# A change to a kernel

A Trainium2 kernel in raw Bass. Each change is traced through the code before it is run; then its result is given, and at the end why.

## The inputs

The reference program's inputs, by name, type and shape:

~~~text
x: float32 [50000, 64]
src: int32 [25000]
dst: int32 [25000]
edge_type_8: int32 [25000]
edge_weight: float32 [25000]
L0_gnn_W_msg: float32 [128, 64]
L0_gnn_b_msg: float32 [64]
L0_gnn_W_upd: float32 [128, 64]
L0_gnn_b_upd: float32 [64]
L1_gnn_W: float32 [64, 64]
L1_gnn_b: float32 [64]
L2_gnn_task_embedding: float32 [64]
L2_gnn_Wq: float32 [64, 64]
L2_gnn_bq: float32 [64]
L2_gnn_Wk: float32 [64, 64]
L2_gnn_bk: float32 [64]
L2_gnn_Wv: float32 [64, 64]
L2_gnn_bv: float32 [64]
L2_gnn_ek_tab: float32 [8, 64]
L2_gnn_ev_tab: float32 [8, 64]
L2_gnn_es_tab: float32 [8, 4]
L2_gnn_eg_tab: float32 [8, 4]
L2_gnn_Wo: float32 [64, 64]
L2_gnn_bo: float32 [64]
L2_gnn_ln1_g: float32 [64]
L2_gnn_ln1_b: float32 [64]
L2_gnn_W1: float32 [64, 128]
L2_gnn_b1: float32 [128]
L2_gnn_W2: float32 [128, 64]
L2_gnn_b2: float32 [64]
L2_gnn_ln2_g: float32 [64]
L2_gnn_ln2_b: float32 [64]
L2_gnn_Wf: float32 [64, 128]
L2_gnn_bf: float32 [128]
L3_gnn_t: float32 [1]
~~~

## The kernel

This version passes the check below. Parts that the changes do not touch are left out, as marked.

~~~python
import numpy as np
import concourse.bass as bass
from concourse import mybir
from contextlib import ExitStack
F32 = mybir.dt.float32
BF16 = mybir.dt.bfloat16
I32 = mybir.dt.int32
F16 = mybir.dt.float16
ALU = mybir.AluOpType
ACT = mybir.ActivationFunctionType
AX = mybir.AxisListType
P = 128
NODES, EDGES, C = 50000, 25000, 64
NH, HD, NET, FF = 4, 16, 8, 128
G = 28
J = 4
SUPER = -(-NODES // (P * G))
NP = SUPER * P * G
# ... lines 19 to 57 left out
def allocate(nc, ctx, net):
    def sb(name, shape, dt=F32):
        return ctx.enter_context(nc.sbuf_tensor(name, shape, dt))
    net.ident = sb("ident", [P, P])
    net.identb = sb("identb", [P, P], BF16)
    net.negidentb = sb("negidentb", [P, P], BF16)
    net.ones = sb("ones", [1, P])
    net.eps = sb("eps", [P, 1])
    net.w_ends = sb("w_ends", [P, P])
    net.b_msg = sb("b_msg", [P, C])
    net.w_upd = sb("w_upd", [P, C])
    net.w_lin = sb("w_lin", [P, P])
    net.wq = sb("wq", [P, C])
    net.wk = sb("wk", [C, C])
    net.wv = sb("wv", [C, CV])
    net.bq = sb("bq", [P, 1])
    net.tabs = sb("tabs", [3 * NET, C + 2 * CV], BF16)
    net.tab_k, net.tab_v, net.tab_l = net.tabs[:, 0:C], net.tabs[:, C:C + CV], net.tabs[:, C + CV:C + 2 * CV]
    net.head_sum = sb("head_sum", [P, CV])
    net.w_out = sb("w_out", [P, P])
    net.w1 = sb("w1", [P, FF])
    net.b1 = sb("b1", [FF, 1])
    net.w2 = sb("w2", [FF, C])
    net.norms = sb("norms", [P, 4, C])
    net.bias_parts = sb("bias_parts", [3, 4, J, C], BF16)
    net.ones3 = sb("ones3", [3, P], BF16)
    net.dst_end = sb("dst_end", [P, TILES], I32)
def rows_of(table, chunk, rows):
    return table[0:NP, :].rearrange("(p n) c -> p n c", p=P)[:, bass.ds(chunk * rows, rows), :]
def prepare(nc, net):
    d = net.dram
    with ExitStack() as ctx:
# ... lines 90 to 164 left out
        loaded, rows_ready, turned_done, cols_ready, past_ready, spread_done, items_ready, stored = map(sem, names)
        parts = (slice(0, 512), slice(512, ITEMS))
        loads = [
# ... lines 168 to 171 left out
            (net.b_msg[:, :], d["L0_gnn_b_msg"][None, :].to_broadcast([P, C])),
# ... lines 173 to 178 left out
            (bk[:, :], d["L2_gnn_bk"][None, :].to_broadcast([NET, C])),
            (bv[:, :], d["L2_gnn_bv"][None, :].to_broadcast([NET, C])),
# ... lines 181 to 190 left out
            (net.norms[:, 0, :], d["L2_gnn_ln1_g"][None, :].to_broadcast([P, C])),
            (net.norms[:, 1, :], d["L2_gnn_ln1_b"][None, :].to_broadcast([P, C])),
            (net.norms[:, 2, :], d["L2_gnn_ln2_g"][None, :].to_broadcast([P, C])),
            (net.norms[:, 3, :], d["L2_gnn_ln2_b"][None, :].to_broadcast([P, C])),
        ]
        all_loaded = 16 * len(loads)
        with nc.Block() as block:
            @block.sync
            def _(sp):
# ... lines 200 to 208 left out
                sp.dma_start(net.dst_rows[0:1].unsqueeze(0), none[:, 0:1]).then_inc(stored, 16)
                sp.dma_start(net.dst_rows[1 + EP:4 + EP].unsqueeze(0), none[:, 0:3]).then_inc(stored, 16)
# ... lines 211 to 258 left out
            def _(v):
# ... lines 260 to 306 left out
                nc.vector.tensor_tensor(lots[:, :, LOT:2 * LOT], tile_in, tile_in[:, :, 0:1].to_broadcast([1, LOTS, LOT]), ALU.subtract)
# ... lines 308 to 356 left out
                for i in range(3):
# ... lines 358 to 360 left out
                    nc.vector.tensor_copy(repeated[i][:, :, :, :], row_parts[i][:, :, :].unsqueeze(2).to_broadcast([1, 4, J, C]))
# ... lines 362 to 368 left out
                nc.vector.tensor_copy(types[:, C + CV:2 * C + CV].rearrange("e (h d) -> e h d", d=HD),
                                      es[:, :].unsqueeze(2).to_broadcast([NET, NH, HD]))
# ... lines 371 to 380 left out
def first_norm(nc, net):
    with ExitStack() as ctx:
# ... lines 383 to 404 left out
        centred, squared, var_ready, rstd_ready, normed, turned, zt_ready, mm_done, src_out, dst_out, pe_turn = map(sem, names)
        LAST = SUPER - 1
        def at(t, d):
            return 2 * t + d, d % 2, t + d // 2
        def end_rows(b, which):
            return po[b][:, :, 0:2 * P].rearrange("p h (r e c) -> p r h e c", r=2, e=2)[:, :, :, which, :]
        def four(tile, i):
            return tile[:, i * J:(i + 1) * J, :].rearrange("p (r h) c -> p r h c", h=2)
        with nc.Block() as block:
            @block.sync
            def _(sp):
# ... lines 416 to 432 left out
                with sp.Fori(0, SUPER // 2 - 2) as t:
# ... lines 434 to 442 left out
                for s in range(2):
                    sp.wait_ge(stored_h[s], 16 * (SUPER // 2))
                    sp.wait_ge(stored_e[s], 32 * (SUPER // 2))
            @block.vector
            def _(v):
                def spread(x):
                    return x.unsqueeze(2).to_broadcast([P, G, C])
# ... lines 450 to 470 left out
                def from_dst(c, subs):
                    r, s, h = c
                    for i in subs:
# ... lines 474 to 476 left out
                        bias = net.b_msg[:, :].unsqueeze(1).unsqueeze(1).to_broadcast([P, 2, 2, C])
# ... lines 478 to 485 left out
                with v.Fori(0, SUPER // 2 - 1) as t:
# ... lines 487 to 491 left out
            def _(pe):
# ... lines 493 to 521 left out
                with pe.Fori(0, SUPER // 2 - 1) as t:
# ... lines 523 to 526 left out
            def _(act):
# ... lines 528 to 563 left out
                with act.Fori(0, SUPER // 2 - 1) as t:
# ... lines 565 to 569 left out
    _, at = nc.values_load_multi_w_load_instructions(row, engines=(nc.tensor.engine,), min_val=0, max_val=BLOCKS - 1,
                                                     skip_runtime_bounds_check_because="the plan is clamped where it is made")
    chunks = pe.value_load(plan[0:1, g * PLAN + CHUNK_AT:g * PLAN + CHUNK_AT + 1], min_val=1, max_val=CHUNKS)
    return at[0:LOT], [u.with_bounds(min_val=0, max_val=LOT - 1) for u in at[LOT:2 * LOT]], chunks
def edge_sums(nc, net, layer, sums):
# ... lines 575 to 577 left out
    with ExitStack() as ctx:
# ... lines 579 to 598 left out
        loaded, cleared, added, msg_ready, hot_ready, multiplied, placed, pe_turn = map(sem, names)
        n_loads = 6 if two else 5
        with nc.Block() as block:
# ... lines 602 to 611 left out
            def _(pool):
                pool.wait_ge(loaded, 16 * n_loads)
                def gather(c):
                    for j in range(J):
                        b = J * c + j
                        if two:
                            pool.indirect_dma_start(msg[:, b, 0:C], None, net.from_src[:, :],
                                                    bass.IndirectOffsetOnAxis(ap=src[:, b:b + 1], axis=0)).then_inc(gathered[c % AHEAD], 16)
                            pool.indirect_dma_start(near[c % 3][:, j, :], None, net.from_dst[:, :],
                                                    bass.IndirectOffsetOnAxis(ap=dst[:, b:b + 1], axis=0)).then_inc(gathered[c % AHEAD], 16)
                        else:
                            pool.indirect_dma_start(msg[:, b, :], None, net.h1d[:, :],
                                                    bass.IndirectOffsetOnAxis(ap=src[:, b:b + 1], axis=0)).then_inc(gathered[c % AHEAD], 16)
# ... lines 625 to 628 left out
                for c in range(CHUNKS + 2 if two else CHUNKS):
                    if c < CHUNKS:
                        if c >= AHEAD:
                            pool.wait_ge(added if two else msg_ready, c - AHEAD + 1)
                        gather(c)
# ... lines 634 to 649 left out
            def _(v):
# ... lines 651 to 658 left out
                def one_hots(g, s, start=False):
                    if not start:
                        v.wait_ge(multiplied, g - 1)
                    nc.vector.tensor_tensor(hot[s][:, :, :], lane[:, LOT * g:LOT * (g + 1)].unsqueeze(2).to_broadcast([P, LOT, P]),
                                            numbers[:, :].unsqueeze(1).to_broadcast([P, LOT, P]), ALU.is_equal).then_inc(hot_ready, 1)
# ... lines 664 to 697 left out
def attention_sums(nc, net):
    with ExitStack() as ctx:
# ... lines 700 to 728 left out
        pt, pg, pq, pk, pv, pl, pr = map(ps, (
# ... lines 730 to 736 left out
        (flags, turned, feat_ready, oht_ready, types_loaded, projected, qs_ready,
         prod_ready, starts_spread, values_done, logits, lm_ready, dm_ready, p_ready, r_ready,
         msg_done, scanned, back, out_ready, pool_turn, pe_turn) = map(sem, names)
        def rows_4(column, c):
            return column[bass.ds(c * CH, CH)].rearrange("(p j) -> p j", j=J)
        with nc.Block() as block:
            @block.sync
            def _(sp):
                def load(c, s):
# ... lines 746 to 749 left out
                    sp.dma_start(etype[s][:, :], net.etype[bass.ds(c * CH, CH)].unsqueeze(0).to_broadcast([T3, CH])).then_inc(loaded[s], 16)
# ... lines 751 to 765 left out
            def _(pool):
                def gather(t, s):
                    pool.wait_ge(loaded[s], 16 * 4 * (t + 1))
                    pool.wait_ge(turned, 2 * t + s + 1)
                    pool.sem_inc(pool_turn, 1)
                    for j in range(J):
                        for half, rows in enumerate((src[s][:, j:j + 1], dst[s][:, 1 + j:2 + j])):
                            pool.indirect_dma_start(ends[s][:, j, half * C:(half + 1) * C], None, net.h2[:, :],
                                                    bass.IndirectOffsetOnAxis(ap=rows, axis=0)).then_inc(gathered[s], 16)
                for s in range(2):
                    gather(0, s)
                with pool.Fori(0, LAST) as t:
                    for s in range(2):
                        gather(t + 1, s)
            @block.tensor
            def _(pe):
# ... lines 782 to 797 left out
                def project(t, s):
# ... lines 799 to 808 left out
                    for j in range(J):
                        last = nc.tensor.matmul(pg[0:CV, j:CH:J], fresh[s][:, j:j + 1].to_broadcast([P, CV]),
# ... lines 811 to 878 left out
            def _(v):
# ... lines 880 to 915 left out
                def divide(t, s):
# ... lines 917 to 924 left out
                    for j in range(J):
                        last = nc.vector.tensor_tensor(
                            out[s][:, j, :].rearrange("p (h d) -> p h d", d=HD),
                            sums_rows[:, j, 0:C].rearrange("p (h d) -> p h d", d=HD),
                            dsum[:, j, :].unsqueeze(2).to_broadcast([P, NH, HD]), ALU.mult)
                    last.then_inc(out_ready, 1)
                nc.vector.memset(scan[1][:, :], 0.0)
                nc.vector.memset(mx[1][:, :], 0.0)
                v.wait_ge(types_loaded, 16)
                types(0, 0, True)
                make_flags(0, 0)
                products(0, 0)
                types(0, 1, True)
                make_flags(0, 1)
                softmax(0, 0)
                sums(0, 0)
                products(0, 1)
                with v.Fori(0, LAST) as t:
                    for s in range(2):
                        types(t + 1, s)
                        make_flags(t + 1, s)
                        softmax(t + s, 1 - s)
                        sums(t + s, 1 - s)
                        products(t + 1, s)
                        divide(t, s)
                softmax(LAST, 1)
                sums(LAST, 1)
                divide(LAST, 0)
                divide(LAST, 1)
def node_update(nc, net, layer, sums=None):
    n = f"u{layer}_"
    TURNS = J if layer == 0 else J // 2
    aggw = C + 1 if layer == 0 else C
    hw = C + 1 if layer == 1 else C
    with ExitStack() as ctx:
        ctx.callback(nc.all_engine_barrier)
        def sb(name, shape, dt=F32):
            return ctx.enter_context(nc.sbuf_tensor(n + name, shape, dt))
        def ps(name):
            return ctx.enter_context(nc.psum_tensor(n + name, [P, 512], F32))
        def sem(name):
            return stage_semaphore(nc, ctx, n + name)
        X = [sb(f"x{s}", [P, G, C]) for s in range(2)]
        if layer == 2:
            A = [sb(f"a{s}", [P, G, C]) for s in range(2)]
        if layer == 1:
            HC = [sb(f"hc{s}", [P, G, C]) for s in range(2)]
            h_mean = [sb(f"h_mean{s}", [P, G]) for s in range(2)]
            meant, x_ready, hc_ready = map(sem, ("meant", "x_ready", "hc_ready"))
        Z = [sb(f"z{s}", [P, G, P if layer == 0 else hw]) for s in range(2)]
        if layer == 2:
            T = [sb(f"t{s}", [P, G, C]) for s in range(2)]
        H = [sb(f"h{s}", [P, G, C if layer == 1 else C + 1]) for s in range(2)]
        chains = 2 if layer == 2 else 1
        XC = [sb(f"xc{n}", [P, G, C]) if layer < 2 or n else None for n in range(chains)]
        SQ = [sb(f"sq{n}", [P, G, C]) for n in range(chains)]
        mean = [sb(f"mean{n}", [P, G]) for n in range(chains)]
        rstd = [sb(f"rstd{n}", [P, G]) for n in range(chains)]
        centred, squared, var_ready, rstd_ready = (
            [sem(f"{x}{n}") for n in range(chains)] for x in ("centred", "squared", "var_ready", "rstd_ready"))
        zt = [sb(f"zt{b}", [P, TURNS * P]) for b in range(2)]
        pt = [ps(f"pt{b}") for b in range(2)]
        po = [ps(f"po{b}") for b in range(2)]
        loaded = [sem(f"loaded{s}") for s in range(2)]
        stored_x = [sem(f"stored_x{s}") for s in range(2)]
        stored_h = [sem(f"stored_h{s}") for s in range(2)]
        names = ("z_ready", "turned", "zt_ready", "mm_done", "evacuated", "inputs_used", "normed", "pe_turn")
        (z_ready, turned, zt_ready, mm_done, evacuated, inputs_used, normed, pe_turn) = map(sem, names)
        if layer == 0:
            inv_count = [sb(f"inv_count{s}", [P, G]) for s in range(2)]
            dinv = [sb(f"dinv{s}", [P, G]) for s in range(2)]
            deg_ready, dinv_ready = map(sem, ("deg_ready", "dinv_ready"))
            earlier_lane = sb("earlier_lane", [P, P])
            all_lanes = sb("all_lanes", [P, P])
            edges_of = sb("edges_of", [P, TILES])
            upto = sb("upto", [P, TILES])
            ones_t = sb("ones_t", [P, TILES])
            has_edge = sb("has_edge", [P, TILES])
            in_tile, of_tile = ps("in_tile"), ps("of_tile")
            lanes_loaded, edges_copied, edges_summed = map(sem, ("lanes_loaded", "edges_copied", "edges_summed"))
        if layer == 2:
            Y = [sb(f"y{s}", [P, G, C]) for s in range(2)]
            TG = [sb(f"tg{s}", [P, G, C]) for s in range(2)]
            node_end = sb("node_end", [P, SUPER, G])
            ends_loaded = sem("ends_loaded")
            u = [sb(f"u{b}", [FF, 2, CH // 2]) for b in range(2)]
# ... lines 1011 to 1018 stand in the diff
        x_out = (net.x1, net.x2, net.out)[layer]
        h_out = (net.h1d, net.h2, net.term0)[layer]
        LAST = SUPER - 1
        in_loads = 2 if layer < 2 else 1
        h_stores = 2 if layer == 1 else 1
        def summed(number, columns=slice(0, C)):
            return sums[:, bass.ds(G * number, G), columns]
        def at(t, d):
            return 2 * t + d, d % 2, t + d // 2
        def attend_phase(j):
            return (2 * j[0] - 1, 1)
        def mlp_phase(j):
            return (2 * j[0] + 2, 0)
        FIRST_PHASE, LAST_PHASE = (0, 0), (2 * LAST + 1, 1)
        with nc.Block() as block:
            @block.sync
            def _(sp):
                def load(c):
                    number, s, _ = c
                    sp.dma_start(Z[s][:, :, 0:hw], rows_of(h_in, number, G)).then_inc(loaded[s], 16)
                    if layer < 2:
                        sp.dma_start(X[s][:, :, :], rows_of(x_in, number, G)).then_inc(loaded[s], 16)
                def load_x(c):
                    number, s, _ = c
                    sp.dma_start(X[s][:, :, :], rows_of(x_in, number, G)).then_inc(loaded_x[s], 16)
                def store_x(c, tile=None):
                    number, s, _ = c
                    rows = summed(number) if tile is None else tile[s][:, :, :]
                    sp.dma_start(rows_of(x_out, number, G), rows).then_inc(stored_x[s], 16)
                load(at(0, 0))
                load(at(0, 1))
                if layer == 0:
                    sp.dma_start(earlier_lane[:, :], net.dram["c_before"][:, :]).then_inc(lanes_loaded, 16)
                def store_h(c):
                    number, s, _ = c
                    sp.dma_start(rows_of(h_out, number, G), H[s][:, :, :]).then_inc(stored_h[s], 16)
                def store_hc(c):
                    number, s, _ = c
                    sp.wait_ge(hc_ready, number + 1)
                    sp.dma_start(rows_of(net.h2c, number, G), HC[s][:, :, :]).then_inc(stored_h[s], 16)
                if layer == 1:
                    def finish(c, hc=None):
                        if hc is not None:
                            store_hc(hc)
                        sp.wait_ge(x_ready, c[0] + 1)
                        store_x(c)
                        sp.wait_ge(normed, c[0] + 1)
                        store_h(c)
                    def step(c, after=None, before=None, hc=None):
                        sp.wait_ge(inputs_used, c[0] + 1)
                        if after is not None:
                            load(after)
                        if before is not None:
                            finish(before, hc)
                    step(at(0, 0), at(0, 2))
                    step(at(0, 1), at(0, 3), at(0, 0))
                    with sp.Fori(0, SUPER // 2 - 2) as t:
                        for d in (2, 3):
                            step(at(t, d), at(t, d + 2), at(t, d - 1), at(t, d - 2))
                    for d in (LAST - 1, LAST):
                        step(at(0, d), None, at(0, d - 1), at(0, d - 2))
                    finish(at(0, LAST), at(0, LAST - 1))
                    store_hc(at(0, LAST))
                elif layer == 0:
                    def step(c, after=None, before=None):
                        sp.wait_ge(inputs_used, c[0] + 1)
                        if after is not None:
                            load(after)
                        store_x(c)
                        if before is not None:
                            sp.wait_ge(normed, before[0] + 1)
                            store_h(before)
                    step(at(0, 0), at(0, 2))
                    step(at(0, 1), at(0, 3), at(0, 0))
                    with sp.Fori(0, SUPER // 2 - 2) as t:
                        for d in (2, 3):
                            step(at(t, d), at(t, d + 2), at(t, d - 1))
                    for d in (LAST - 1, LAST):
                        step(at(0, d), None, at(0, d - 1))
                    sp.wait_ge(normed, SUPER)
                    store_h(at(0, LAST))
                else:
                    load_x(at(0, 0))
                    load_x(at(0, 1))
                    sp.dma_start(node_end[:, :, :], net.node_end[0:NP].rearrange("(p n g) -> p n g", n=SUPER, p=P)).then_inc(ends_loaded, 16)
# ... lines 1104 to 1106 left out
                    def swap_x(t, d):
                        sp.wait_ge(tail_ready, at(t, d)[0] + 1)
# ... lines 1109 to 1112 left out
                    with sp.Fori(0, SUPER // 2 - 2) as t:
# ... lines 1114 to 1119 left out
                    for d in (LAST - 1, LAST):
                        sp.wait_ge(tail_ready, d + 1)
                        store_h(at(0, d))
                        store_x(at(0, d), X)
                for s in range(2):
                    sp.wait_ge(stored_x[s], 16 * (SUPER // 2))
                    sp.wait_ge(stored_h[s], 16 * h_stores * (SUPER // 2))
            @block.tensor
            def _(pe):
# ... lines 1129 to 1139 left out
                def set_bias(b, which):
                    nc.tensor.matmul(po[b][:, 0:J * C], net.ones3[:, :],
                                     net.bias_parts[:, which, :, :].rearrange("k j c -> k (j c)"), start=True, stop=False)
# ... lines 1143 to 1162 left out
                def mlp(c, phase):
                    number, s, _ = c
                    pe.wait_ge(t_ready, number + 1)
                    def up(i):
# ... lines 1167 to 1172 left out
                        last.then_inc(up_done, 1)
                    def down(i):
                        b = (phase[1] + i) % 2
                        pe.wait_ge(gelu_done, number * SUBS + i + 1)
# ... lines 1177 to 1184 left out
                    turn(T[s], phase, 0, False)
                    turn(T[s], phase, 1, False)
                    up(0)
                    for i in range(SUBS):
                        if i + 1 < SUBS:
                            up(i + 1)
                        if i + 2 < SUBS:
                            turn(T[s], phase, i + 2, False)
# ... lines 1193 to 1198 left out
                if layer < 2:
# ... lines 1200 to 1205 left out
                    for d in range(SUPER):
                        step(at(0, d), d == 0)
                else:
# ... lines 1209 to 1215 left out
                    with pe.Fori(0, SUPER // 2 - 1) as t:
# ... lines 1217 to 1221 left out
            def _(act):
# ... lines 1223 to 1228 left out
                def gelu(c, phase, i):
                    q, b = phase[0] * SUBS + i, (phase[1] + i) % 2
                    act.wait_ge(up_done, c[0] * SUBS + i + 1)
                    act.wait_ge(mm_done, q - 1)
                    nc.scalar.activation(u[b][:, :, :], pf[b][:, :, 0:CH // 2], ACT.Gelu, bias=net.b1[:, :]).then_inc(gelu_done, 1)
                def square_attended(c):
                    act.wait_ge(inputs_used, c[0] + 1)
                    nc.scalar.activation(SQ[0][:, :, :], T[c[1]][:, :, :], ACT.Square, scale=C ** -0.5).then_inc(squared[0], 1)
# ... lines 1237 to 1245 left out
                if layer < 2:
# ... lines 1247 to 1259 left out
                    with act.Fori(0, SUPER // 2 - 1) as t:
# ... lines 1261 to 1265 left out
                else:
# ... lines 1267 to 1297 left out
                    with act.Fori(0, SUPER // 2 - 2) as t:
# ... lines 1299 to 1306 left out
            def _(v):
                def spread(x):
                    return x.unsqueeze(2).to_broadcast([P, G, C])
                def channels(x):
                    return x.unsqueeze(1).to_broadcast([P, G, C])
# ... lines 1312 to 1327 left out
                def evacuate(c, phase, i, m):
# ... lines 1329 to 1338 left out
                    elif m == 0:
                        nc.vector.tensor_tensor(T[s][:, rows, :], got, Z[s][:, rows, :], ALU.add).then_inc(evacuated, 1)
                    else:
                        nc.vector.tensor_tensor(Y[s][:, rows, :], got, TG[s][:, rows, :], ALU.add).then_inc(evacuated, 1)
                def counts(c):
                    number, s, h = c
                    nc.vector.tensor_scalar(dinv[s][:, :], summed(number, slice(C, C + 1)).rearrange("p g c -> p (g c)"), 1.0, None, ALU.max)
                    v.drain()
                    nc.vector.reciprocal(inv_count[s][:, :], dinv[s][:, :]).then_inc(deg_ready, 1)
                def roots(c):
                    v.wait_ge(dinv_ready, c[0] + 1)
                    nc.vector.reciprocal(dinv[c[1]][:, :], dinv[c[1]][:, :])
                if layer < 2:
                    def norm_step(c, i):
                        number, s, h = c
                        if i == 0:
                            total(summed(number))
                            if layer == 0:
                                v.wait_ge(stored_h[s], 16 * h)
                                nc.vector.tensor_copy(H[s][:, :, C], dinv[s][:, :])
                        elif i == 1:
                            centre(summed(number))
                        elif i == 3:
                            variance(number)
                        elif i == 5:
                            if layer == 1:
                                v.wait_ge(stored_h[s], 16 * h_stores * h)
                            scale(H[s][:, :, 0:C], number, relu=True).then_inc(normed, 1)
                        elif i == 6 and layer == 1:
                            v.drain()
                            nc.vector.tensor_reduce(h_mean[s][:, :], H[s][:, :, :], AX.X, ALU.add)
                            v.drain()
                            nc.vector.tensor_scalar(h_mean[s][:, :], h_mean[s][:, :], 1.0 / C, None, ALU.mult).then_inc(meant, 1)
                    def step(c, before=None, after=None):
                        v.wait_ge(loaded[c[1]], 16 * in_loads * (c[2] + 1))
                        for i in range(SUBS):
                            evacuate(c, (c[0], c[1]), i, 0)
                            if before is not None:
                                norm_step(before, i)
                            if layer == 0 and after is not None and i == 4:
                                counts(after)
                            elif layer == 0 and after is not None and i == 6:
                                roots(after)
                        v.drain()
                        v.sem_inc(inputs_used, 1)
                    def last_edges():
                        v.wait_ge(edges_summed, 1)
                        nc.vector.tensor_tensor_scan(upto[:, :], ones_t[:, :], of_tile[:, 0:TILES], 0.0, ALU.mult, ALU.add)
                        nc.vector.tensor_scalar(has_edge[:, :], edges_of[:, :], 0.0, None, ALU.is_gt)
                        nc.vector.tensor_tensor(edges_of[:, :], edges_of[:, :], in_tile[:, 0:TILES], ALU.add)
                        v.drain()
                        nc.vector.tensor_tensor(upto[:, :], upto[:, :], of_tile[:, 0:TILES], ALU.subtract)
                        v.drain()
                        nc.vector.tensor_tensor(upto[:, :], upto[:, :], edges_of[:, :], ALU.add)
                        v.drain()
                        nc.vector.tensor_tensor(net.dst_end[:, :], upto[:, :], has_edge[:, :], ALU.mult)
                    if layer == 0:
                        nc.vector.memset(all_lanes[:, :], 1.0)
                        nc.vector.memset(ones_t[:, :], 1.0)
                        nc.vector.tensor_copy(edges_of[:, :], sums[:, 0:TILES, C])
                        v.drain()
                        v.sem_inc(edges_copied, 1)
                        counts(at(0, 0))
                        roots(at(0, 0))
                        last_edges()
                    step(at(0, 0), after=at(0, 1))
                    with v.Fori(0, SUPER // 2 - 1) as t:
                        for d in (1, 2):
                            step(at(t, d), at(t, d - 1), at(t, d + 1))
                    step(at(0, LAST), at(0, LAST - 1))
                    for i in range(SUBS):
                        norm_step(at(0, LAST), i)
                else:
                    def attend(c, phase, x=None, t=None, y=None):
                        for i in range(SUBS):
                            if c is not None:
                                if i == 0:
                                    v.wait_ge(loaded[c[1]], 16 * in_loads * (c[2] + 1))
                                evacuate(c, phase, i, 0)
                            if x is not None and i == 0:
                                v.wait_ge(stored_h[x[1]], 16 * x[2])
                                nc.vector.tensor_copy(H[x[1]][:, :, C:C + 1], node_end[:, bass.ds(x[0], 1), :].rearrange("p n g -> p g n"))
                                scale(H[x[1]][:, :, 0:C], 2 * x[0] + 1, 1, relu=True).then_inc(normed, 1)
                            elif t is not None and i == 1:
                                scale(T[t[1]][:, :, :], t[0], rows=T[t[1]][:, :, :]).then_inc(t_ready, 1)
                            elif y is not None and i == 2:
# ... lines 1425 to 1430 stand in the diff
                        v.drain()
                        if c is not None:
                            v.sem_inc(inputs_used, 1)
# ... lines 1434 to 1441 stand in the diff
                                    variance(t[0])
                            if y is not None:
                                xs, ys = X[y[1]][:, :, :], Y[y[1]][:, :, :]
                                if i == 0:
                                    scale(ys, 2 * y[0], 1)
                                elif i == 1:
                                    v.drain()
                                    nc.vector.tensor_tensor(ys, ys, channels(net.norms[:, 2, :]), ALU.mult)
                                elif i == 2:
                                    v.drain()
                                    v.wait_ge(loaded_x[y[1]], 16 * (y[2] + 1))
                                    nc.vector.tensor_tensor(xs, xs, ys, ALU.add)
                                elif i == 3:
                                    v.drain()
                                    total(xs, 1)
                                elif i == 4:
                                    centre(xs, 1)
                                elif i == 5:
                                    variance(2 * y[0] + 1, 1)
                        v.drain()
                        if c is not None:
                            total(Y[c[1]][:, :, :], 1)
                    v.wait_ge(ends_loaded, 16)
                    attend(at(0, 0), FIRST_PHASE)
                    mlp(None, None, t=at(0, 0))
                    attend(at(0, 1), attend_phase(at(0, 1)), t=at(0, 0))
                    mlp(at(0, 0), mlp_phase(at(0, 0)), t=at(0, 1))
                    attend(at(0, 2), attend_phase(at(0, 2)), None, at(0, 1), at(0, 0))
                    mlp(at(0, 1), mlp_phase(at(0, 1)), at(0, 2), at(0, 0))
                    attend(at(0, 3), attend_phase(at(0, 3)), at(0, 0), at(0, 2), at(0, 1))
                    mlp(at(0, 2), mlp_phase(at(0, 2)), at(0, 3), at(0, 1))
                    with v.Fori(0, SUPER // 2 - 2) as t:
                        for d in (4, 5):
                            attend(at(t, d), attend_phase(at(t, d)), at(t, d - 3), at(t, d - 1), at(t, d - 2))
                            mlp(at(t, d - 1), mlp_phase(at(t, d - 1)), at(t, d), at(t, d - 2))
                    attend(None, None, at(0, LAST - 2), at(0, LAST), at(0, LAST - 1))
                    mlp(at(0, LAST), LAST_PHASE, None, at(0, LAST - 1))
                    attend(None, None, at(0, LAST - 1), None, at(0, LAST))
                    mlp(None, None, None, at(0, LAST))
                    attend(None, None, at(0, LAST))
            @block.gpsimd
            def _(pool):
                if layer == 0:
                    with pool.Fori(0, SUPER // 2) as t:
                        for s in range(2):
                            pool.wait_ge(loaded[s], 16 * in_loads * (t + 1))
                            pool.wait_ge(deg_ready, 2 * t + s + 1)
                            nc.gpsimd.tensor_tensor(Z[s][:, :, C:P], summed(2 * t + s),
                                                    inv_count[s][:, :].unsqueeze(2).to_broadcast([P, G, C]), ALU.mult).then_inc(z_ready, 1)
                elif layer == 1:
                    def joined(c):
                        number, s, h = c
                        pool.wait_ge(loaded[s], 16 * in_loads * (h + 1))
                        nc.gpsimd.tensor_tensor(summed(number), summed(number), Z[s][:, :, C:C + 1].to_broadcast([P, G, C]), ALU.mult)
                        pool.drain()
                        nc.gpsimd.tensor_tensor(summed(number), summed(number), Z[s][:, :, 0:C], ALU.add).then_inc(z_ready, 1)
                    def biased(c):
                        pool.wait_ge(centred[0], c[0] + 1)
                        nc.gpsimd.tensor_tensor(summed(c[0]), summed(c[0]), net.norms[:, 3, :].unsqueeze(1).to_broadcast([P, G, C]),
                                                ALU.add).then_inc(x_ready, 1)
                    def less_mean(c):
                        number, s, h = c
                        pool.wait_ge(meant, number + 1)
                        pool.wait_ge(stored_h[s], 16 * h_stores * h)
                        nc.gpsimd.tensor_tensor(HC[s][:, :, :], H[s][:, :, :], h_mean[s][:, :].unsqueeze(2).to_broadcast([P, G, C]),
                                                ALU.subtract).then_inc(hc_ready, 1)
                    joined(at(0, 0))
                    joined(at(0, 1))
                    joined(at(0, 2))
                    biased(at(0, 0))
                    with pool.Fori(0, SUPER // 2 - 2) as t:
                        for d in (1, 2):
                            less_mean(at(t, d - 1))
                            joined(at(t, d + 2))
                            biased(at(t, d))
                    less_mean(at(0, LAST - 3))
                    joined(at(0, LAST))
                    biased(at(0, LAST - 2))
                    for d in (LAST - 1, LAST):
                        less_mean(at(0, d - 1))
# ... lines 1522 to 1532 stand in the diff
                            pool.wait_ge(inputs_used, number - 1)
                        for j in range(G):
                            tile = G * number + j
                            pool.indirect_dma_start(A[s][:, j, :], None, net.attended[:, :],
# ... lines 1537 to 1546 stand in the diff
LIST_LANE = -(-(EP + 2 * CH) // P)
LIST_ROWS = 1 + P * LIST_LANE
LIST_CHUNKS = -(-EDGES // CH)
def sort_by_source(nc, net):
    with ExitStack() as ctx:
        ctx.callback(nc.all_engine_barrier)
        def sb(name, shape, dt=F32):
            return ctx.enter_context(nc.sbuf_tensor("s_" + name, shape, dt))
        def ps(name):
            return ctx.enter_context(nc.psum_tensor("s_" + name, [P, 512], F32))
        def sem(name):
            return stage_semaphore(nc, ctx, "s_" + name)
        before_f = sb("before_f", [P, P])
        iota = sb("iota", [P, TILES])
        lanes_iota = sb("lanes_iota", [P, 2])
        short_iota = sb("short_iota", [P, TILES], F16)
        short_lane = sb("short_lane", [P, BLOCKS], F16)
        minus_lane = sb("minus_lane", [P, 1])
        one = sb("one", [P, 1])
        earlier = sb("earlier", [P, SET * P])
        lane_of = sb("lane_of", [P, BLOCKS])
        tile_of = sb("tile_of", [P, BLOCKS])
        key = sb("key", [P, BLOCKS])
        col_src = sb("col_src", [P, BLOCKS], I32)
        col_dst = sb("col_dst", [P, BLOCKS], I32)
        col_weight = sb("col_weight", [P, BLOCKS])
        rec = sb("rec", [P, BLOCKS, 4], I32)
        place = sb("place", [P, BLOCKS], I32)
        kept_lane = sb("kept_lane", [P, KEPT, SET, P], BF16)
        kept_tile = sb("kept_tile", [P, KEPT, SET, TILES], BF16)
        ring_lane = [sb(f"ring_lane{s}", [P, SET, P], BF16) for s in range(2)]
        ring_tile = [sb(f"ring_tile{s}", [P, SET, TILES], BF16) for s in range(2)]
        key_row = [sb(f"key_row{s}", [P, SET * P]) for s in range(2)]
        lane_row = [sb(f"lane_row{s}", [P, SET * P], BF16) for s in range(2)]
        distance = [sb(f"distance{s}", [P, SET * P], BF16) for s in range(2)]
        lane_turned = [sb(f"lane_turned{s}", [P, SET * P], BF16) for s in range(2)]
        start_hi = [sb(f"start_hi{s}", [P, TILES], BF16) for s in range(2)]
        start_lo = [sb(f"start_lo{s}", [P, TILES], BF16) for s in range(2)]
        equal = [sb(f"equal{q}", [P, (q + 1) * P], BF16) for q in range(SET)]
        picked = [sb(f"picked{q}", [P, TILES], BF16) for q in range(SET)]
        ahead = [sb(f"ahead{s}", [P, SET]) for s in range(2)]
        rank = [sb(f"rank{s}", [P, SET]) for s in range(2)]
        zero_row = sb("zero_row", [1, TILES], BF16)
        ones_lo = sb("ones_lo", [P, TILES])
        per_node = sb("per_node", [P, TILES])
        upto = sb("upto", [P, TILES])
        has_edge = sb("has_edge", [P, TILES])
        start = sb("start", [P, TILES])
        last_of = sb("last_of", [P, TILES])
        node_below = sb("node_below", [P, 1])
        none = sb("none", [1, 4], I32)
        minus = sb("minus", [1, 1])
        blank = sb("blank", [P, LIST_LANE], I32)
        zeros = sb("zeros", [P, G * (C + 1)])
        histogram, smaller = ps("histogram"), ps("smaller")
        counts = [ps(f"counts{s}") for s in range(2)]
        starts_of = [ps(f"starts_of{q}") for q in range(SET)]
        names = ("loaded", "made", "hot", "set_counted", "node_counted", "node_summed", "below_ready", "node_ends_ready", "node_ends_stored",
                 "filled", "cleared", "measured", "lane_ready", "hi_ready", "lo_ready", "summed", "found", "ranked", "compared", "placed",
                 "scattered", "pool_turn", "pe_turn")
        (loaded, made, hot, set_counted, node_counted, node_summed, below_ready, node_ends_ready, node_ends_stored,
         filled, cleared, measured, lane_ready, hi_ready, lo_ready, summed, found, ranked, compared, placed,
         scattered, pool_turn, pe_turn) = map(sem, names)
        row_loaded = [sem(f"row_loaded{s}") for s in range(2)]
        N_LOADS = 8
        def hots_of(g):
            if g < KEPT:
                return kept_lane[:, g, :, :], kept_tile[:, g, :, :]
            return ring_lane[g % 2][:, :, :], ring_tile[g % 2][:, :, :]
        with nc.Block() as block:
            @block.sync
            def _(sp):
                for tile, table in ((lane_of, net.lane_cols), (tile_of, net.tile_cols), (iota, net.dram["c_iota"]), (before_f, net.dram["c_before"]),
                                    (lanes_iota, net.dram["c_row0"]), (col_src, net.src_cols), (col_dst, net.dst_cols), (col_weight, net.weight_cols)):
                    sp.dma_start(tile[:, :], table[:, :]).then_inc(loaded, 16)
                def load_rows(g):
                    part = slice(g * SET * P, (g + 1) * SET * P)
                    sp.dma_start(key_row[g % 2][:, :], net.src_key[part].unsqueeze(0).to_broadcast([P, SET * P])).then_inc(row_loaded[g % 2], 16)
                    sp.dma_start(lane_row[g % 2][:, :], net.src_lane[part].unsqueeze(0).to_broadcast([P, SET * P])).then_inc(row_loaded[g % 2], 16)
                for g in range(2):
# ... lines 1627 to 1631 left out
                for later in net.lists:
                    sp.dma_start(later.src[0:1].unsqueeze(0), minus[:, :]).then_inc(filled, 16)
# ... lines 1634 to 1642 left out
                for i in range(SUPER):
# ... lines 1644 to 1655 left out
                sp.wait_ge(cleared, (SUPER + 18) * 16)
            @block.vector
            def _(v):
# ... lines 1659 to 1674 left out
                def one_hots(g):
                    to_lane, to_tile = hots_of(g)
                    nc.vector.tensor_tensor(to_lane, short_lane[:, SET * g:SET * (g + 1)].unsqueeze(2).to_broadcast([P, SET, P]),
                                            short_iota[:, 0:P].unsqueeze(1).to_broadcast([P, SET, P]), ALU.is_equal)
# ... lines 1679 to 1806 left out
def diffuse(nc, net):
# ... lines 1808 to 1810 left out
    with ExitStack() as ctx:
# ... lines 1812 to 1819 left out
        before = sb("before", [P, P], BF16)
# ... lines 1821 to 1882 left out
        (loaded, set_up, ready, counted, spread, moved, hot_ready, packed, kept_ready, passed_read, scanned, back,
         column_ready, out_ready, stepped, turn_sp, turn_pool, turn_pe, turn_act, seen, step_turn,
         tail_loaded, tail_gathered, diags_ready, diags_spread, ends_ready, follows_done, flow_ready, flowed, total_ready, summed,
         tail_out_ready, tail_stored, joined) = map(sem, names)
# ... lines 1887 to 1986 left out
        with nc.Block() as block:
            @block.sync
            def _(sp):
                for dst, src in ((before_f, "c_before"), (ratios, "c_ratios"), (pos0, "c_pos0"), (row0, "c_row0"), (slots, "c_slots")):
                    sp.dma_start(dst[:, :], net.dram[src][:, :]).then_inc(loaded, 16)
                sp.dma_start(tcol[:, :], net.dram["L3_gnn_t"][None, :].to_broadcast([P, 1])).then_inc(loaded, 16)
# ... lines 1993 to 2011 left out
                def tail(n):
                    now = net.lists[1 - SPLIT % 2]
                    for i in range(2):
                        sp.dma_start(tail_rsrc[:, i:i + 1], now.src[1 + i:1 + i + P].unsqueeze(1)).then_inc(tail_loaded, 16)
                    sp.dma_start(tail_idx[:, :], now.idx[1:1 + P].unsqueeze(1)).then_inc(tail_loaded, 16)
                    sp.dma_start(tail_rw[:, :], now.w[1:1 + P].unsqueeze(1)).then_inc(tail_loaded, 16)
                def finish(parity, first, c, s, n):
# ... lines 2019 to 2025 left out
                    sp.dma_start(then.src[bass.ds(at + 1, CH)].unsqueeze(0), kept[s][SRC:SRC + 1, :]).then_inc(passed_on[s], 16)
                    sp.dma_start(then.idx[bass.ds(at + 1, CH)].unsqueeze(0), kept_i[s][IDX:IDX + 1, :]).then_inc(passed_on[s], 16)
                    sp.dma_start(then.w[bass.ds(at + 1, CH)].unsqueeze(0), kept[s][WEIGHT:WEIGHT + 1, :]).then_inc(passed_on[s], 16)
# ... lines 2029 to 2031 left out
            def _(pool):
# ... lines 2033 to 2057 left out
                def begin_join(n):
                    all_added(n)
                    for i in range(SUPER):
# ... lines 2061 to 2063 left out
                def join(n):
                    begin_join(n)
                    pool.wait_ge(joined, 16 * SUPER)
                def tail(n):
# ... lines 2068 to 2072 left out
                    pool.wait_ge(joined, 16 * SUPER)
# ... lines 2074 to 2079 left out
            def _(pe):
                pe.wait_ge(set_up, 1)
                def finish(parity, first, c, s, n):
# ... lines 2083 to 2087 left out
                    for j in range(J):
                        nc.tensor.matmul(pk[0:W, j:CH:J], keep[:, j:j + 1].to_broadcast([P, W]), net.identb[:, :], start=True, stop=True)
# ... lines 2090 to 2140 left out
            def _(v):
# ... lines 2142 to 2156 left out
                def finish(parity, first, c, s, n):
# ... lines 2158 to 2180 left out
                    nc.vector.tensor_tensor(prod[:, :, 0:C], near[s][:, :, 0:C], wl[:, :].unsqueeze(2).to_broadcast([P, J, C]),
# ... lines 2182 to 2264 left out
def host_layout(inputs):
# ... lines 2266 to 2268 left out
    o["L1_gnn_WT"] = np.ascontiguousarray(a["L1_gnn_W"].T)
# ... lines 2270 to 2295 left out
    net = Net()
    net.dram = dram
    net.x_in, net.etype, net.out = dram["x"], dram["etype"], out
    def table(name, rows, cols, dt=F32):
        return nc.dram_tensor(name, [rows, cols], dt, kind="Internal").ap()
    net.h0 = table("h0", NP, C)
    net.h1d = table("h1d", NP, C + 1)
    net.h2 = table("h2", NP, C)
    net.h2c = table("h2c", NP, C)
    net.x1 = table("x1", NP, C)
    net.x2 = table("x2", NP, C)
    net.from_src = table("from_src", NP, C)
    net.from_dst = table("from_dst", NP, C)
    net.src_cols = table("src_cols", P, BLOCKS, I32)
    net.dst_cols = table("dst_cols", P, BLOCKS, I32)
    net.item_lane = table("item_lane", P, ITEMS)
    net.lot_plan = table("lot_plan", 1, LOTS * PLAN, I32)
    net.lot_first = table("lot_first", 1, LOTS + 1, I32)
    net.src_rows = nc.dram_tensor("src_rows", [EP], I32, kind="Internal").ap()
    net.dst_rows = nc.dram_tensor("dst_rows", [EP + 4], I32, kind="Internal").ap()
    net.flows = table("flows", NP, C)
    net.attended = table("attended", 1 + EP, C)
    net.term0 = table("term0", NP, C + 1)
    net.terms = [table(f"terms{p}", EP + 2 * CH, C + 1) for p in range(2)]
    net.lane_cols = table("lane_cols", P, BLOCKS)
    net.tile_cols = table("tile_cols", P, BLOCKS)
    net.weight_cols = table("weight_cols", P, BLOCKS)
    net.src_key = nc.dram_tensor("src_key", [EP], F32, kind="Internal").ap()
    net.src_lane = nc.dram_tensor("src_lane", [EP], BF16, kind="Internal").ap()
    net.node_end = nc.dram_tensor("node_end", [NP], F32, kind="Internal").ap()
    net.lists0 = table("list0", LIST_ROWS, 4, I32)
    def column(name, dt=F32):
        return nc.dram_tensor(name, [LIST_ROWS], dt, kind="Internal").ap()
    net.lists = []
# ... lines 2330 to 2356 left out
~~~

## The check

Each version is built for the chip and then run in the instruction-level simulator with its race detector on. The run must end, and the outputs must be finite and agree with the reference within bounds. A version can fail by a data race, a semaphore race, a deadlock, NaN or inf, wrong values, a read of memory that it has not written, or a refusal by the build. The simulator fills memory that was never written with NaN and refuses most reads of bytes that still belong to an earlier tile. The race detector takes semaphore waits and drains, with what follows from them, as order. Queue order serves between TensorE's matmuls and transposes, except in the row-tile case below; on another engine it does not order a compute instruction's write after an earlier compute instruction's read, whatever the distance. It also counts as data races, when nothing orders them, two engines on one PSUM bank and 32-partition quadrant, reads included; two matmuls from different row tiles of one tiling mode into one bank and quadrant; and two Pool instructions in which different Q7 cores both read or both write the same 16 partitions, the cores being counted from each operand's start partition. A wait on an engine's compute instruction covers its earlier compute instructions. Most reads of SBUF or PSUM bytes last written under another tensor's name are refused, padding included.

## Change 1, to the kernel above

~~~diff
--- before.py
+++ after.py
@@ -1011,8 +1011,8 @@
             pf = [ctx.enter_context(nc.psum_tensor(f"{n}pf{b}", [P, 2, 512], F32)) for b in range(2)]
             loaded_x = [sem(f"loaded_x{s}") for s in range(2)]
             gathered = [[sem(f"gathered{s}_{i}") for i in range(SUBS)] for s in range(2)]
-            up_done, gelu_done, t_ready, tg_ready, tail_ready = map(
-                sem, ("up_done", "gelu_done", "t_ready", "tg_ready", "tail_ready"))
+            up_done, gelu_done, t_ready, tail_ready = map(
+                sem, ("up_done", "gelu_done", "t_ready", "tail_ready"))
         weight = (net.w_upd, net.w_lin, net.w_out)[layer]
         x_in = (net.x_in, net.x1, net.x2)[layer]
         h_in = (net.h0, net.h1d, net.h2c)[layer]
@@ -1425,6 +1425,9 @@
                                 centre(Y[y[1]][:, :, :], 1)
                             elif y is not None and i == 5:
                                 variance(2 * y[0], 1)
+                            if t is not None and i == 3:
+                                v.drain()
+                                nc.vector.tensor_tensor(TG[t[1]][:, :, :], T[t[1]][:, :, :], channels(net.norms[:, 0, :]), ALU.mult)
                             if x is not None and i == 4:
                                 v.drain()
                                 nc.vector.tensor_tensor(X[x[1]][:, :, :], X[x[1]][:, :, :], H[x[1]][:, :, 0:C], ALU.add).then_inc(tail_ready, 1)
@@ -1434,8 +1437,6 @@
                     def mlp(c, phase, t=None, y=None):
                         for i in range(SUBS):
                             if c is not None:
-                                if i == 0:
-                                    v.wait_ge(tg_ready, c[0] + 1)
                                 evacuate(c, phase, i, 1)
                             if t is not None:
                                 if i == 2:
@@ -1522,11 +1523,6 @@
                         biased(at(0, d))
                     less_mean(at(0, LAST))
                 else:
-                    def channels(which):
-                        return net.norms[:, which, :].unsqueeze(1).to_broadcast([P, G, C])
-                    def gained(c):
-                        pool.wait_ge(t_ready, c[0] + 1)
-                        nc.gpsimd.tensor_tensor(TG[c[1]][:, :, :], T[c[1]][:, :, :], channels(0), ALU.mult).then_inc(tg_ready, 1)
                     def gather(c):
                         number, s, h = c
                         if h > 0:
@@ -1537,10 +1533,8 @@
                                                     bass.IndirectOffsetOnAxis(ap=net.dst_end[:, tile:tile + 1], axis=0)).then_inc(gathered[s][j // J], 16)
                     gather(at(0, 0))
                     gather(at(0, 1))
-                    for d in range(SUPER):
-                        gained(at(0, d))
-                        if d + 2 < SUPER:
-                            gather(at(0, d + 2))
+                    for d in range(2, SUPER):
+                        gather(at(0, d))
 SET = 4
 SETS = BLOCKS // SET
 KEPT = 30
~~~

### Trace

1. The diff, hunk by hunk.
   - Semaphore list: `tg_ready` goes; `up_done, gelu_done, t_ready, tail_ready` stay, four names for four results.
   - `attend`: at `i == 3`, when `t` is given, a `v.drain()` and a Vector `tensor_tensor` writing `TG[t[1]]` from `T[t[1]]` and `net.norms[:, 0, :]`.
   - `mlp`: the wait `v.wait_ge(tg_ready, c[0] + 1)` goes.
   - Pool: the local `channels` and `gained` go, with the wait on `t_ready` and the Pool multiply.
   - Pool loop: `gather(at(0, d))` for d in 2..13, with nothing between.

2. Names and shapes. Vector already has `def channels(x): return x.unsqueeze(1).to_broadcast([P, G, C])`, and the new call passes `net.norms[:, 0, :]`, shape [128, 64], giving [128, 28, 64]. The removed Pool helper took an index and built the same view, so row 0 (`L2_gnn_ln1_g`) is still the factor. `TG`, `T` and the product are all [128, 28, 64] F32 in SBUF. Both inputs start at partition 0, so the quadrant hang that the Trainium skill describes for VectorE inputs starting in different quadrants does not arise. No storage is added.

3. Is every `TG` written before it is read? SUPER = ceil(50000 / 3584) = 14, LAST = 13.
   - Chunks passed as `t` to `attend`: 0 in `attend(at(0, 1), ..., t=at(0, 0))`, then 1 and 2 in the next two calls. The loop `v.Fori(0, 5)` with d = 4, 5 passes 2t + 3 and 2t + 4: 3, 4 on the first trip, 7, 8 on the middle trip t = 2, and 11, 12 on the last. The closing `attend(None, None, at(0, LAST - 2), at(0, LAST), at(0, LAST - 1))` gives 13.
   - Chunks passed as `c` to `mlp`: 0, 1, 2, then `at(t, d - 1)`, 3 to 12, then 13.
   - Each `mlp(c)` directly follows the `attend` with `t = c`. In the loop with d = 4, both use slot 1; with d = 5, slot 0. The sets and slots match.

4. Is the new branch reachable? It is a separate `if`, after the `x`/`t`/`y` chain, and does not depend on `c`. At `attend(None, None, ...)` with t = 13 the loop still runs i = 0..6, so i = 3 is reached. SUBS is the 7 of G / J, as indexed by `gathered[s][j // J]`.

5. Does the multiply see the scaled `T`? At i = 1, `scale(T[t[1]], t[0], rows=T[t[1]])` rewrites `T` in place on Vector. The Trainium skill says that the pipeline DRAIN does not make a same-engine read-after-write safe. The new block therefore needs its explicit `v.drain()`, and that line stands between the i = 1 write and the i = 3 read. The helper body is left out, but its returned last instruction carries `t_ready`, and the drain covers everything earlier on this engine. The value is the normalised, rectification-free `T`, the same one that the Pool read after `t_ready`.

6. Does the reader see `TG`? `evacuate(c, phase, i, 1)` reads `TG[s][:, rows, :]` on Vector, now without the `tg_ready` wait. Between them lies the unconditional `v.drain()` after the loop in `attend`, before `v.sem_inc(inputs_used, 1)`. The same-engine read-after-write is ordered.

7. Can the new write overtake earlier reads of the same slot? For chunk 2, slot 0 is last read in `mlp(at(0, 0), ...)`. That body ends its loop with `v.drain()`, then comes `attend` with t = 1 and later the one with t = 2. For the loop's chunk 3, slot 1 was read in `mlp(at(0, 1), ...)`, again drained. On the last call, chunk 13 follows the drained `mlp` of chunk 11. The write-after-read closes on that drain.

8. Can `T` be overwritten while the multiply still reads it? The next write of `T[0]` after chunk 0 is `evacuate` with m = 0 in `attend(at(0, 2), ...)`, two drains later (end of `attend(1)`, end of `mlp(0)`). The removed `tg_ready` wait protected this against a Pool reader, and that reader no longer exists. PE reads of `T` for chunk 0 are covered separately: `mlp(0)` evacuates its `down` products, which come after its `turn(T[s], ...)`. PE, ACT and Vector reading `T` together are reads only, and `T` is in SBUF, so PSUM's bank rule is not involved.

9. What ordering left Pool? Formerly `gained(d)` waited for `t_ready >= d + 1` before `gather(d + 2)`. That signal arises at i = 1 of `attend(d + 1)`, later than the inputs_used count d + 1 raised at the end of `attend(d)`. Now `gather` can run a little earlier, so does its remaining wait suffice? For number = 2, h = 1: `pool.wait_ge(inputs_used, 1)`, raised after chunk 0's evacuation; for 8, 7; for 13, 12. Slot s's previous occupant is number - 2, whose count is exactly number - 1. Chunk number - 2's results leave PE only after its turned `A` was consumed, so a reader of `A` feeding that product is finished. The `turn` and `evacuate` bodies are partly left out, so any other reader of `A` cannot be seen.

10. Can `gathered[s][i]` mix two chunks? Each takes four increments of 16 per chunk. The Trainium skill warns that in-flight DMAs sharing a semaphore can fill each other's count. Chunk 2's DMAs start after inputs_used 1, by which time chunk 0's 64 had been awaited to produce its rows. Chunk 1 uses the other slot's semaphores. The increments stay behind the earlier waits.

11. Deadlock. Vector loses a wait on Pool, Pool loses a wait on Vector. Pool's remaining waits on `inputs_used` need attend of number - 2, which needs only gathers already issued (0 and 1 without waits). The chain progresses to 13. `t_ready` keeps its PE waiter `pe.wait_ge(t_ready, number + 1)`. A leftover use of `tg_ready` in unseen lines cannot be excluded, but none is printed.

12. Weighing. No printed line yields a failure. The riskiest new access is the `TG` read in `evacuate` without the `tg_ready` wait, closed by `v.drain()` at the end of `attend`; the next is the earlier `gather` into `A`, closed by `pool.wait_ge(inputs_used, number - 1)`. The forecast is that the version passes.

Verdict before the run: it passes the check (chance of passing: 92 in 100).

### Result

The version passed the check. It also gave the right result on a Trainium2 chip.

## Why change 1 passed

A near version failed with a data race:

~~~text
RaceCondition: Single-core race (core 0)
READ(u2_t0) without proper synchronization with prior op WRITE(u2_t0) which is DVE instruction #2966, but this READ is only synchronized with DVE instructions through #2965.
Prior Instruction I-40866 : DVE TensorTensor out=[dt.float32@u2_t0_set:[[1792, 128], [1, 1792]]] in=[dt.float32@u2_t0_set:[[1792, 128], [1, 1792]], dt.float32@u2_rstd0_set:[[28, 128], [1, 28], [0, 64]]] op=AluOpType.mult  update:S[u2_t_ready]++1
Current Instruction I-40871 : DVE TensorTensor out=[dt.float32@u2_tg0_set:[[1792, 128], [1, 1792]]] in=[dt.float32@u2_t0_set:[[1792, 128], [1, 1792]], dt.float32@norms_set:[[256, 128], [0, 28], [1, 64]]] op=AluOpType.mult 
~~~

From that version to this one:

~~~diff
--- before.py
+++ after.py
@@ -1427,4 +1427,5 @@
                                 variance(2 * y[0], 1)
                             if t is not None and i == 3:
+                                v.drain()
                                 nc.vector.tensor_tensor(TG[t[1]][:, :, :], T[t[1]][:, :, :], channels(net.norms[:, 0, :]), ALU.mult)
                             if x is not None and i == 4:
~~~

The place most easily broken is inside `attend`. At i = 1, `scale(T[t[1]][:, :, :], t[0], rows=T[t[1]][:, :, :]).then_inc(t_ready, 1)` rewrites T in place on Vector, and at i = 3 the new multiply reads T on the same engine. The removed Pool code had the order from `pool.wait_ge(t_ready, c[0] + 1)`. With the multiply on Vector, the new `v.drain()` before it is the only printed line that gives that order.

The near version lacks exactly that line. Its message names the pair: I-40866, the multiply by `u2_rstd0` that writes `u2_t0` and updates `u2_t_ready`, and I-40871, which reads `u2_t0` into `u2_tg0`. The reader was synchronised only through DVE #2965, while the writer is #2966.

The deciding rule comes from the message and from a skill page: the Trainium skill says that Vector's built-in pipeline DRAIN does not make a same-engine read-after-write safe without a semaphore. The explicit drain supplies the order.

The later read in `evacuate(c, phase, i, 1)` is ordered by the unconditional `v.drain()` that closes `attend`. The same drains separate the next TG write from the earlier reads. Pool's earlier gathers still wait for `inputs_used`.

The trace in hindsight. Step 5 decided it: the `v.drain()` between the i = 1 write and the i = 3 read is the line whose absence failed the near version. Recounts agree: 14 chunks, `t` covering 0 to 13, the loop's last trip passing 11 and 12, and `gather` of 13 waiting for 12.

Step 12 ranked the `evacuate` read as riskiest, but the near run points to the T read of step 5. Steps 5, 8, 9 and 10 leaned partly on left-out bodies of `scale`, `turn` and `evacuate`, and step 4 on SUBS = 7, inferred from `j // J`. The pass settles, in the simulator, the doubts about another reader of `A` and a leftover `tg_ready`; the chip run also gave the right result.

To carry over. When a multiply moves from Pool, where a semaphore wait ordered it, onto the Vector engine that produces its input, check for an explicit drain or wait between producer and reader, since Vector's program order alone does not make that read safe.
